# A change to a kernel

A Trainium2 kernel in Tile for eight cores. Each change is traced through the code before it is run; then its result is given, and at the end why.

## The inputs

From the reference program:

~~~python
kernel_name = 'mk_macaron_d1_jaxref_r4_876934'
~~~

The reference program's inputs, by name, type and shape, before any split over the cores:

~~~text
L0_attn_x: bfloat16 [2, 2048, 256]
L0_attn_W1_q: bfloat16 [512, 64]
L0_attn_W2_q: bfloat16 [512, 64]
L0_attn_W1_k: bfloat16 [256, 64]
L0_attn_W2_k: bfloat16 [256, 64]
L0_attn_W_v: bfloat16 [256, 256]
L0_attn_b_v: bfloat16 [256]
L0_attn_W_o: bfloat16 [256, 256]
L0_attn_b_o: bfloat16 [256]
L0_ffn_gate_w: bfloat16 [16, 256]
L0_ffn_gate_b: bfloat16 [16]
L0_ffn_We1: bfloat16 [16, 256, 128]
L0_ffn_be1: bfloat16 [16, 128]
L0_ffn_We2: bfloat16 [16, 128, 256]
L0_ffn_be2: bfloat16 [16, 256]
L0_ffn_We3: bfloat16 [16, 256, 128]
L0_ffn_be3: bfloat16 [16, 128]
L0_ffn_ws1: bfloat16 [256, 256]
L0_ffn_bs1: bfloat16 [256]
L0_ffn_ws2: bfloat16 [256, 256]
L0_ffn_bs2: bfloat16 [256]
L0_ffn_ws3: bfloat16 [256, 256]
L0_ffn_bs3: bfloat16 [256]
~~~

## The kernel

This version passes the check below.

~~~python
import numpy as np
import ml_dtypes
import concourse.bass as bass
import concourse.tile as tile
from concourse import mybir
BF = mybir.dt.bfloat16
F32 = mybir.dt.float32
AF = mybir.ActivationFunctionType
ALU = mybir.AluOpType
AX = mybir.AxisListType.X
ET = mybir.EngineType
PAIRS = [(0, 1), (0, 2), (0, 3), (1, 2), (1, 3), (2, 3)]
JSIGN = [1, -1, 1, 1, -1, 1]
GROUPS8 = [list(range(8))]
C0, C1 = 272, 256
def input_shard_spec():
    return {"L0_attn_x": ("core_a", None, None)}
def head_of(g, cq):
    jp, ip = g // 2, g % 2
    jj, ii = cq // 2, cq % 2
    return 4 * (2 * jp + jj) + 2 * ip + ii
def const_tables():
    bf = np.zeros((128, 128 * 3 + 1024 + 256), np.float32)
    bf[:, 0:128] = np.eye(128)
    row = np.arange(128)
    grp = np.where(row % 32 < 24, (row // 32) * 4 + (row % 32) // 6, -1 - row)
    bf[:, 128:256] = (grp[:, None] == grp[None, :]) * (grp[:, None] >= 0)
    bf[:, 256:384] = np.where(row[None, :] >= row[:, None], 3.0e38, 0.0)
    for wk, perm in ((0, False), (1, True)):
        sel = np.zeros((128, 4, 128), np.float32)
        for j in range(4):
            for i in range(4):
                for cc in range(6):
                    a, b = PAIRS[5 - cc if perm else cc]
                    roles = [(0, a), (1, b), (0, b), (1, a)]
                    if perm and JSIGN[cc] < 0:
                        roles = roles[2:] + roles[:2]
                    for ty, (s, f) in enumerate(roles):
                        sel[64 * s + 16 * j + 4 * i + f, ty, 32 * j + 6 * i + cc] = 1.0
        bf[:, 384 + 512 * wk:896 + 512 * wk] = sel.reshape(128, 512)
    for ip in range(2):
        for cq in range(4):
            for d in range(16):
                src = 16 * (4 * (cq // 2) + 2 * ip + cq % 2) + d
                bf[src, 1408 + 128 * ip + 32 * cq + d] = 1.0
    f = np.zeros((128, 144), np.float32)
    q = row % 32
    for i in range(4):
        f[:, i] = ((q >= 6 * i) & (q < 6 * i + 6)) * 6.0 ** -0.5
    f[:, 4:8] = 1.0
    f[:, 4] = 0.0
    f[:, 8] = q == 24
    f[:, 9] = 1e-5
    f[:, 10] = 0.5 * 17 * np.log(2.0)
    f[:, 11:15] = row[:, None] == 32 * np.arange(4)[None, :] + 16
    f[:, 16:144] = np.eye(128)
    return bf.astype(ml_dtypes.bfloat16), f
class K:
    def __init__(self, tc, ins, outs, ctx):
        self.tc, self.nc = tc, tc.nc
        self.ins = {k[3:]: v for k, v in ins.items()}
        self.out = outs[0]
        nc = tc.nc
        self.pid = nc.partition_id()
        self.r = nc.snap(self.pid % 4)
        self.b4 = (self.pid // 4) * 4
        P = lambda name, bufs, **kw: ctx.enter_context(tc.tile_pool(name=name, bufs=bufs, **kw))
        self.cst = P("cst", 1)
        self.wk = P("wk", 2)
        self.exq = P("exq", 4)
        self.ps = P("ps", 2, space=bass.MemoryType.PSUM)
    def psA(self):
        return self.ps.tile([128, 2, 512], F32, name="A", tag="A", bufs=2)
    def psO(self):
        return self.ps.tile([128, 512], F32, name="O", tag="O", bufs=1)
    def psM(self, dt=F32):
        return self.ps.tile([128, 512 if dt == F32 else 1024], dt, name="M", tag="M", bufs=3)
    def load(self):
        nc, I, c = self.nc, self.ins, self.cst
        x, r = I["attn_x"], self.r
        bfn, fn = const_tables()
        cb_d = nc.inline_tensor(bfn, name="cstb_dram")
        cf_d = nc.inline_tensor(fn, name="cstf_dram")
        self.xc = c.tile([128, 4, 256], BF, name="xc")
        self.xh = c.tile([128, 256], BF, name="xh")
        nc.vector.memset(self.xh[:], 0.0)
        x4 = x[0].rearrange("(T m r i) d -> T r m i d", m=4, r=4, i=32)
        ld = lambda eng, T: eng.dma_start(out=self.xc[:, T, :], in_=x4[T, bass.ds(r, 1)].rearrange("o m i d -> (o m) i d"))
        ld(nc.sync, 0)
        ld(nc.scalar, 1)
        nc.sync.dma_start(
            out=self.xh[1:16, :],
            in_=x[0, 127:127 + 15 * 128, :].rearrange("(m t) d -> m t d", t=128)[:, bass.ds(r * 32, 1), :].rearrange("m o d -> m (o d)"),
        )
        nc.scalar.dma_start(out=self.xh[0:1, :], in_=x[0][bass.ds((r * 32 + 127) % 128, 1), :])
        ld(nc.sync, 2)
        ld(nc.scalar, 3)
        self.tab(False)
        cb = c.tile([128, 1664], BF, name="cstb")
        cf = c.tile([128, 144], F32, name="cstf")
        nc.gpsimd.dma_start(out=cb[:, 0:384], in_=cb_d[:, 0:384])
        nc.gpsimd.dma_start(out=cf[:], in_=cf_d[:, :])
        self.gnat = c.tile([16, 256], BF, name="gnat")
        nc.scalar.dma_start(out=self.gnat[:], in_=I["ffn_gate_w"][:, :])
        self.gb = c.tile([128, 16], BF, name="gb")
        nc.scalar.dma_start(out=self.gb[:], in_=I["ffn_gate_b"].rearrange("(o e) -> o e", o=1).broadcast_to([128, 16]))
        self.ident, self.G, self.tri = cb[:, 0:128], cb[:, 128:256], cb[:, 256:384]
        self.selq, self.selk = cb[:, 384:896], cb[:, 896:1408]
        self.selo = [cb[:, 1408:1536], cb[:, 1536:1664]]
        self.im, self.hm4, self.e24 = cf[:, 0:4], cf[:, 4:8], cf[:, 8:9]
        self.eps, self.lnsc, self.dsel, self.identf = cf[:, 9:10], cf[:, 10:11], cf[:, 11:15], cf[:, 16:144]
        self.bst = c.tile([36, 128], BF, name="bst")
        nc.sync.dma_start(out=self.bst[0:16, :], in_=I["ffn_be1"][:, :])
        nc.sync.dma_start(out=self.bst[16:32, :], in_=I["ffn_be3"][:, :])
        nc.gpsimd.dma_start(out=self.bst[32:34, :], in_=I["ffn_bs1"].rearrange("(s i) -> s i", s=2))
        nc.gpsimd.dma_start(out=self.bst[34:36, :], in_=I["ffn_bs3"].rearrange("(s i) -> s i", s=2))
        nc.gpsimd.dma_start(out=cb[:, 384:1664], in_=cb_d[:, 384:1664])
        self.wnat = c.tile([128, 3, 2, 128], BF, name="wnat")
        for s, nm in ((0, "W1"), (1, "W2")):
            nc.gpsimd.dma_start(out=self.wnat[:, 2, :, 64 * s:64 * s + 64], in_=I[f"attn_{nm}_k"].rearrange("(p k) e -> p k e", k=2))
            for h in range(2):
                nc.gpsimd.dma_start(out=self.wnat[:, h, :, 64 * s:64 * s + 64],
                                    in_=I[f"attn_{nm}_q"][256 * h:256 * h + 256].rearrange("(p k) e -> p k e", k=2))
        self.wo = c.tile([128, 2, 256], BF, name="wo")
        nc.gpsimd.dma_start(out=self.wo[:], in_=I["attn_W_o"].rearrange("(k p) e -> p k e", k=2))
        self.ws1 = c.tile([128, 2, 256], BF, name="ws1")
        self.ws3 = c.tile([128, 2, 256], BF, name="ws3")
        self.ws2 = c.tile([128, 2, 256], BF, name="ws2")
        nc.sync.dma_start(out=self.ws1[:], in_=I["ffn_ws1"].rearrange("(p k) i -> p k i", k=2))
        nc.sync.dma_start(out=self.ws3[:], in_=I["ffn_ws3"].rearrange("(p k) i -> p k i", k=2))
        self.w1, self.w3, self.w2 = [], [], []
        for q in range(4):
            for nm, lst in (("1", self.w1), ("3", self.w3)):
                t = c.tile([128, 4, 2, 128], BF, name=f"w{nm}_{q}")
                nc.sync.dma_start(out=t[:], in_=I["ffn_We" + nm][4 * q:4 * q + 4].rearrange("e (p k) i -> p e k i", k=2))
                lst.append(t)
            if q == 0:
                nc.sync.dma_start(out=self.ws2[:], in_=I["ffn_ws2"].rearrange("(s p) d -> p s d", s=2))
            t = c.tile([128, 4, 256], BF, name=f"w2_{q}")
            nc.sync.dma_start(out=t[:], in_=I["ffn_We2"][4 * q:4 * q + 4].rearrange("e i d -> i e d"))
            self.w2.append(t)
        self.be2a = c.tile([128, 256], BF, name="be2a")
        nc.vector.memset(self.be2a[:], 0.0)
        nc.sync.dma_start(out=self.be2a[0:16, :], in_=I["ffn_be2"][:, :])
        nc.sync.dma_start(out=self.be2a[16:17, :], in_=I["ffn_bs2"].rearrange("(o d) -> o d", o=1))
        self.wv = c.tile([128, 2, 256], BF, name="wv")
        nc.sync.dma_start(out=self.wv[:], in_=I["attn_W_v"].rearrange("(p k) e -> p k e", k=2))
        self.bv = c.tile([128, 2, 1], BF, name="bv")
        nc.sync.dma_start(out=self.bv[:], in_=I["attn_b_v"].rearrange("(k p o) -> p k o", k=2, o=1))
        self.bo = c.tile([128, 2], BF, name="bo")
        nc.sync.dma_start(out=self.bo[:], in_=I["attn_b_o"].rearrange("(p k) -> p k", k=2))
        self.cbt = [c.tile([128, 5, 128], BF, name=f"cbt{w}") for w in range(2)]
        self.warm = c.tile([128, 512], BF, name="warm")
        nc.vector.memset(self.warm[:], 0.0)
        self.ones = c.tile([128, 128], BF, name="ones")
        nc.vector.memset(self.ones[:], 1.0 / 256.0)
        nc.vector.memset(self.cbt[0][:], 0.0)
        nc.vector.memset(self.cbt[0][:, :, 16:17], 1.0)
        for i in range(16):
            wp = self.psA()
            nc.tensor.matmul(wp[:, 0, 0:512], lhsT=self.ones[:], rhs=self.warm[:], start=True, stop=True)
        self.va = []
        for ch in range(2):
            va = c.tile([128, 8, 16, 32], BF, name=f"va{ch}")
            nc.gpsimd.memset(va[:], 0.0)
            nc.gpsimd.memset(va[:, :, :, 16:17], 1.0)
            self.va.append(va)
        nc.gpsimd.memset(self.cbt[1][:], 0.0)
        nc.gpsimd.memset(self.cbt[1][:, :, 16:17], 1.0)
    def prep_ffn(self):
        nc, c = self.nc, self.cst
        self.gT = c.tile([128, 2, 16], BF, name="gT")
        pt = self.psM(BF)
        for k in range(2):
            nc.tensor.transpose(pt[:, 16 * k:16 * k + 16], self.gnat[:, k::2], self.ident[0:16, 0:16])
        nc.vector.tensor_copy(self.gT[:].rearrange("p k e -> p (k e)"), pt[:, 0:32])
        pt = self.psM(BF)
        nc.tensor.transpose(pt[:, 0:36], self.bst[:, :], self.ident[0:36, 0:36])
        self.bias = c.tile([128, 36], F32, name="bias")
        nc.vector.tensor_copy(self.bias[:], pt[:, 0:36])
        self.mask = c.tile([128, 32], BF, name="mask")
        nc.vector.tensor_copy(self.mask[:], self.tri[:, bass.ds(self.r * 32, 32)])
        self.hm = c.tile([128, 1], F32, name="hm")
        nc.vector.tensor_copy(self.hm[:], self.hm4[:, bass.ds(self.r, 1)])
    def prep_attn(self):
        nc, c = self.nc, self.cst
        self.W = []
        for w in range(3):
            Wt = c.tile([128, 2, 4, 128], BF, name=f"Wext{w}")
            pt = self.psM(BF)
            for k in range(2):
                nc.tensor.transpose(pt[:, 128 * k:128 * k + 128], self.wnat[:, w, k, :], self.ident)
            nt = self.wk.tile([128, 256], BF, name="natT", tag="natT")
            nc.scalar.copy(nt[:], pt[:, 0:256])
            for k in range(2):
                pm = self.psM()
                nc.tensor.matmul(pm[:], lhsT=nt[:, 128 * k:128 * k + 128], rhs=self.selk if w == 2 else self.selq, start=True, stop=True)
                nc.scalar.copy(Wt[:, k].rearrange("p a b -> p (a b)"), pm[:])
            self.W.append(Wt)
        self.wop = c.tile([128, 4, 256], BF, name="wop")
        for g in range(4):
            pm = self.psM()
            nc.tensor.matmul(pm[:, 0:256], lhsT=self.selo[g % 2], rhs=self.wo[:, g // 2, :], start=True, stop=True)
            nc.scalar.copy(self.wop[:, g, :], pm[:, 0:256])
        pt = self.psM()
        for kc in range(2):
            for hc in range(2):
                nc.tensor.matmul(pt[:, kc:kc + 1], lhsT=self.wo[:, hc, kc::2], rhs=self.bv[:, hc, :],
                                 start=(hc == 0), stop=(hc == 1))
        self.bot = c.tile([128, 2], F32, name="bot")
        nc.vector.tensor_tensor(self.bot[:], pt[:, 0:2], self.bo[:], ALU.add)
    def tab(self, silu):
        self.nc.scalar.preload_act_table_set("silu_and_others" if silu else "natural_log_exp_and_others")
    def ln1(self):
        nc, wk, c = self.nc, self.wk, self.cst
        st = c.tile([128, 5, 6], F32, name="l1st")
        mv = c.tile([128, 5, 2], F32, name="l1mv")
        rs = c.tile([128, 5], F32, name="l1rs")
        nb = c.tile([128, 5], F32, name="l1nb")
        src = [self.xh[:]] + [self.xc[:, t, :] for t in range(4)]
        for t in range(5):
            nc.vector.bn_stats(st[:, t, :], src[t])
            nc.vector.bn_aggr(mv[:, t, :], st[:, t, :])
        nc.scalar.activation(rs[:], mv[:, :, 1], AF.Ln, bias=self.eps)
        nc.scalar.activation(rs[:], rs[:], AF.Exp, scale=-0.5)
        nc.vector.scalar_tensor_tensor(nb[:], mv[:, :, 0], -1.0, rs[:], ALU.mult, ALU.mult)
        self.xT = c.tile([128, 2, 528], BF, name="xT")
        self.xn1 = c.tile([128, 2, 528], BF, name="xn1")
        xt = c.tile([128, 5, 256], BF, name="l1x")
        for t in range(5):
            nc.vector.tensor_scalar(xt[:, t, :], src[t], rs[:, t:t + 1], nb[:, t:t + 1], ALU.mult, ALU.add)
        for dst, get in ((self.xn1, lambda t: xt[:, t, :]), (self.xT, lambda t: src[t])):
            for t in range(5):
                w = 16 if t == 0 else 128
                o = 0 if t == 0 else 128 * t - 112
                pt = self.psM(BF)
                for k in range(2):
                    nc.tensor.transpose(pt[:, w * k:w * k + w], get(t)[0:w, k::2], self.ident[0:w, 0:w])
                eng = nc.vector.tensor_copy if dst is self.xn1 else nc.scalar.copy
                eng(dst[:, :, o:o + w], pt[:, 0:2 * w].rearrange("p (k t) -> p k t", k=2))
    def ln_T(self, xb, xsrc, n, name, bg=False):
        nc = self.nc
        mean = self.psM()
        for k in range(2):
            nc.tensor.matmul(mean[:, 0:n], lhsT=self.ones[:], rhs=xb[:, k, :], start=(k == 0), stop=(k == 1))
        d = self.wk.tile([128, 2 * 272], F32, name="ln_d", tag="ln_d", bufs=1)[:, 0:2 * n].rearrange("p (k t) -> p k t", k=2)
        nc.vector.tensor_tensor(d, xsrc, mean[:, 0:n].unsqueeze(1).broadcast_to([128, 2, n]), ALU.subtract)
        sq = self.wk.tile([128, 2 * 272], BF, name="ln_sq", tag="ln_sq", bufs=1)[:, 0:2 * n].rearrange("p (k t) -> p k t", k=2)
        if bg:
            nc.vector.tensor_tensor(sq, d, d, ALU.mult)
        else:
            yield
            nc.scalar.activation(sq, d, AF.Square)
        var = self.psM()
        for k in range(2):
            nc.tensor.matmul(var[:, 0:n], lhsT=self.ones[:], rhs=sq[:, k, :], start=(k == 0), stop=(k == 1))
        for _ in range(3 if bg else 1):
            yield
        rs = self.wk.tile([128, 272], F32, name="ln_rs", tag="ln_rs", bufs=1)[:, 0:n]
        nc.scalar.activation(rs, var[:, 0:n], AF.Ln, bias=self.eps)
        nc.scalar.activation(rs, rs, AF.Exp, scale=-0.5)
        xn = self.cst.tile([128, 2, n], BF, name=name)
        nc.vector.tensor_tensor(xn[:], d, rs.unsqueeze(1).broadcast_to([128, 2, n]), ALU.mult)
        self.xn = xn
    def gate(self, xn, n, cbt, nm, bg=False):
        nc, wk = self.nc, self.wk
        starts = list(range(n % 128, n, 128))
        if n % 128:
            starts = [0] + starts
        NT = len(starts)
        lg = self.psM()
        for ti, s in enumerate(starts):
            for k in range(2):
                nc.tensor.matmul(lg[:, 16 * ti:16 * ti + 16], lhsT=xn(k)[:, s:s + 128], rhs=self.gT[:, k, :],
                                 start=(ti == 0 and k == 0), stop=(k == 1), skip_group_check=True)
        T = lambda nm_, *sh: wk.tile([128, NT, *sh], F32, name=nm_, tag=f"{nm_}{NT}", bufs=1)
        V = nc.vector
        b16 = lambda ap: ap.unsqueeze(2).broadcast_to([128, NT, 16])
        lg3 = lg[:, 0:16 * NT].rearrange("p (t e) -> p t e", e=16)
        mx = T("g_mx")
        V.reduce_max(mx[:], lg3, axis=AX)
        ex = T("g_ex", 16)
        V.tensor_tensor(ex[:], lg3, b16(mx[:]), ALU.subtract)
        if bg:
            yield
            yield
        nc.scalar.activation(ex[:], ex[:], AF.Exp)
        sm = T("g_sm")
        V.reduce_sum(sm[:], ex[:], axis=AX)
        V.reciprocal(sm[:], sm[:])
        pr = T("g_pr", 16)
        V.tensor_tensor(pr[:], ex[:], b16(sm[:]), ALU.mult)
        sc = T("g_sc", 16)
        V.tensor_tensor(sc[:], pr[:], self.gb[:].unsqueeze(1).broadcast_to([128, NT, 16]), ALU.add)
        s2 = sc[:].rearrange("p t (g h f) -> p (t g) h f", h=2, f=2)
        m2 = T("g_m2", 4, 2)[:].rearrange("p t g h -> p (t g) h")
        a2 = T("g_a2", 4, 2)[:].rearrange("p t g h -> p (t g) h")
        V.tensor_tensor(m2, s2[:, :, :, 0], s2[:, :, :, 1], ALU.max)
        V.tensor_tensor(a2, s2[:, :, :, 0], s2[:, :, :, 1], ALU.add)
        t1 = T("g_t1", 4)[:].rearrange("p t g -> p (t g)")
        gs = T("g_gs", 4)[:].rearrange("p t g -> p (t g)")
        V.tensor_tensor(t1, m2[:, :, 0], m2[:, :, 1], ALU.add)
        V.tensor_tensor(gs, a2[:, :, 0], a2[:, :, 1], ALU.max)
        V.tensor_tensor(gs, gs, t1, ALU.max)
        g2 = gs.rearrange("p (t h f) -> p t h f", h=2, f=2)
        M = T("g_M", 2)
        mm = T("g_mm", 2)
        V.tensor_tensor(M[:], g2[:, :, :, 0], g2[:, :, :, 1], ALU.max)
        V.tensor_tensor(mm[:], g2[:, :, :, 0], g2[:, :, :, 1], ALU.min)
        th = T("g_th")
        th2 = T("g_th2")
        V.tensor_tensor(th[:], M[:, :, 0], M[:, :, 1], ALU.min)
        V.tensor_tensor(th2[:], mm[:, :, 0], mm[:, :, 1], ALU.max)
        V.tensor_tensor(th[:], th[:], th2[:], ALU.max)
        kp = T("g_kp", 4)
        V.tensor_tensor(kp[:], gs.rearrange("p (t g) -> p t g", g=4), th[:].unsqueeze(2).broadcast_to([128, NT, 4]), ALU.is_ge)
        V.tensor_scalar(kp[:], kp[:], -1.0, 1e30, ALU.add, ALU.mult)
        sc4 = sc[:].rearrange("p t (g f) -> p (t g) f", f=4)
        V.tensor_tensor(sc4, sc4, kp[:].rearrange("p t g -> p (t g)").unsqueeze(2).broadcast_to([128, NT * 4, 4]), ALU.add)
        t8 = T("g_t8", 8)
        for ti in range(NT):
            V.max(t8[:, ti, :], sc[:, ti, :])
        V.tensor_tensor(sc[:], sc[:], t8[:, :, 1:2].broadcast_to([128, NT, 16]), ALU.is_ge)
        V.tensor_tensor(cbt[:, 0:NT, 0:16], sc[:], pr[:], ALU.mult)
        cT = self.cst.tile([128, n], BF, name=f"cT{nm}")
        pt = self.psM(BF)
        for ti, s in enumerate(starts):
            nc.tensor.transpose(pt[:, 128 * ti:128 * ti + 128], cbt[:, ti, :], self.ident)
        h = n % 128
        if h:
            V.tensor_copy(cT[:, 0:h], pt[:, 0:h])
        V.tensor_copy(cT[:, h:n], pt[:, 128 * NT - (n - h):128 * NT])
        cdr = nc.dram_tensor(f"cdr{nm}", [16, n], BF)
        nc.sync.dma_start(out=cdr[:, :], in_=cT[0:16, :])
        parts = [(C0, 528)] if n == 528 else [(0, n)]
        self.cB = [None] if n == 528 else []
        for a, b in parts:
            cB = self.cst.tile([128, 16 * 272], BF, name=f"cB{nm}_{a}", tag="cB0" if nm == "g2" or (nm == "g1" and a == 0) else "cB1")
            cB = cB[:, 0:16 * (b - a)].rearrange("p (e t) -> p e t", e=16)
            nc.sync.dma_start(out=cB, in_=cdr[:, a:b].unsqueeze(0).broadcast_to([128, 16, b - a]))
            self.cB.append(cB)
        self.cT = cT
    def experts(self, e):
        if e < 16:
            q, f = e // 4, e % 4
            return (lambda k: self.w1[q][:, f, k, :], lambda k: self.w3[q][:, f, k, :], lambda k: self.w2[q][:, f, k::2],
                    self.bias[:, e:e + 1], self.bias[:, 16 + e:17 + e])
        s = e - 16
        return (lambda k: self.ws1[:, k, 128 * s:128 * s + 128], lambda k: self.ws3[:, k, 128 * s:128 * s + 128],
                lambda k: self.ws2[:, s, k::2], self.bias[:, 32 + s:33 + s], self.bias[:, 34 + s:35 + s])
    ORDER = [16, 17] + list(range(16))
    def y_tiles(self, n):
        if n <= 256:
            t = self.psM()
            return [t[:, 0:n], t[:, 256:256 + n]], True
        return [self.psO()[:, 0:n], self.psM()[:, 0:n]], False
    def w2_mm(self, y, shared, e, first, g):
        W2 = self.experts(e)[2]
        for k in range(2):
            self.nc.tensor.matmul(y[k], lhsT=W2(k), rhs=g, start=first and (k == 0 or not shared), stop=False, skip_group_check=True)
    def w2_end(self, y, cT):
        for k in range(2):
            self.nc.tensor.matmul(y[k], lhsT=self.be2a[:, k::2], rhs=cT, start=False, stop=True, skip_group_check=True)
    def ffn_direct(self, xn, n, cT, cB):
        nc, wk = self.nc, self.wk
        y, shared = self.y_tiles(n)
        ws = []
        if cB is not None:
            WB = self.cst.tile([128, 18 * 256], BF, name="f_wb", tag="hb3")
        for e in self.ORDER:
            W1, W3, _, b1, b3 = self.experts(e)
            h = self.psA()
            for hi, W in ((0, W1), (1, W3)):
                for k in range(2):
                    nc.tensor.matmul(h[:, hi, 0:n], lhsT=W(k), rhs=xn(k), start=(k == 0), stop=(k == 1))
            s1 = wk.tile([128, 272], BF, name="f_s", tag="f_s", bufs=3)[:, 0:n]
            nc.scalar.activation(s1, h[:, 0, 0:n], AF.Silu, bias=b1)
            if cB is None:
                w = wk.tile([128, 272], BF, name="f_w", tag="f_w", bufs=4)[:, 0:n]
            else:
                w = WB[:, 256 * len(ws):256 * len(ws) + 256]
            nc.vector.scalar_tensor_tensor(w, h[:, 1, 0:n], b3, s1, ALU.add, ALU.mult)
            ws.append(w)
            if e < 16:
                g = wk.tile([128, 272], BF, name="f_g", tag="f_g", bufs=3)[:, 0:n]
                if cB is None:
                    cp = self.psM()
                    nc.tensor.matmul(cp[:, 0:n], lhsT=self.ident[:, e:e + 1].broadcast_to([128, 128]), rhs=cT, start=True, stop=True)
                    cs = wk.tile([128, 272], BF, name="f_c", tag="f_c", bufs=3)[:, 0:n]
                    nc.scalar.copy(cs, cp[:, 0:n])
                    nc.vector.tensor_tensor(g, w, cs, ALU.mult)
                else:
                    nc.vector.tensor_tensor(g, w, cB[:, e, :], ALU.mult)
            else:
                g = w
            self.w2_mm(y, shared, e, e == 16, g)
        self.w2_end(y, cT)
        return y
    def fb_h(self, xn, cB, wide):
        nc = self.nc
        n = 256
        H1 = self.cst.tile([128, 18 * 256], BF, name="fb_h1", tag="hb1")[:].rearrange("p (e t) -> p e t", e=18)
        H3 = self.cst.tile([128, 18 * 256], BF, name="fb_h3", tag="hb3")[:].rearrange("p (e t) -> p e t", e=18)
        self.H13 = H1, H3
        t = None
        for i, e in enumerate(self.ORDER):
            W1, W3, _, b1, b3 = self.experts(e)
            if wide:
                if i % 2 == 0:
                    t = self.psA()
                h = t[:, i % 2, :]
            else:
                h = self.psM()[:]
            for hi, W in ((0, W1), (1, W3)):
                for k in range(2):
                    nc.tensor.matmul(h[:, 256 * hi:256 * hi + n], lhsT=W(k), rhs=xn(k), start=(k == 0 and hi == 0),
                                     stop=(k == 1), skip_group_check=True)
            if wide:
                nc.scalar.activation(H1[:, i, :], h[:, 0:n], AF.Identity, bias=b1)
            else:
                nc.vector.tensor_scalar(H1[:, i, :], h[:, 0:n], b1, None, ALU.add)
            if e < 16:
                nc.vector.scalar_tensor_tensor(H3[:, i, :], h[:, 256:256 + n], b3, cB[:, e, :], ALU.add, ALU.mult)
            else:
                nc.vector.tensor_scalar(H3[:, i, :], h[:, 256:256 + n], b3, None, ALU.add)
            yield
    def fb_silu(self):
        nc = self.nc
        H1, H3 = self.H13
        self.tab(True)
        for a in range(0, 18, 9):
            nc.scalar.activation(H1[:, a:a + 9, :], H1[:, a:a + 9, :], AF.Silu)
        self.tab(False)
        for a in range(0, 18, 3):
            (nc.gpsimd if a % 2 else nc.vector).tensor_tensor(H3[:, a:a + 3, :], H1[:, a:a + 3, :], H3[:, a:a + 3, :], ALU.mult)
    def fb_w2(self, cT):
        H3 = self.H13[1]
        y, shared = self.y_tiles(256)
        for i, e in enumerate(self.ORDER):
            self.w2_mm(y, shared, e, e == 16, H3[:, i, :])
            if i % 3 == 2:
                yield
        self.w2_end(y, cT)
        self.y = y
    def resid(self, y, x, n, nm, bg=False):
        nc = self.nc
        x2 = self.cst.tile([128, 2, n], F32, name=nm)
        xb = self.wk.tile([128, 2 * 272], BF, name="r_b", tag="r_b")[:, 0:2 * n].rearrange("p (k t) -> p k t", k=2)
        for k in range(2):
            nc.vector.scalar_tensor_tensor(x2[:, k, :], y[k], 0.5, x[:, k, :], ALU.mult, ALU.add)
            if bg:
                nc.gpsimd.tensor_copy(xb[:, k, :], x2[:, k, :])
            else:
                nc.scalar.copy(xb[:, k, :], x2[:, k, :])
        return x2, xb
    def ext_norm(self, srcs, out, bg=False):
        nc, wk = self.nc, self.wk
        nt = len(srcs) * 2
        pr = []
        for hi in range(2):
            p = self.psM()
            for half in range(2):
                a = 0
                for (Wt, xs) in srcs:
                    for k in range(2):
                        nc.tensor.matmul(p[:, 256 * half:256 * half + 256], lhsT=Wt[:, k, 2 * hi + half, :], rhs=xs(k),
                                         start=(a == 0 and half == 0), stop=(a == nt - 1), skip_group_check=True)
                        a += 1
            a = wk.tile([128, 256], F32, name="e_a", tag="e_a", bufs=2)
            if not bg:
                yield
            (nc.vector.tensor_copy if bg else nc.scalar.copy)(a[:], p[:, 0:256])
            m = wk.tile([128, 256], F32, name="e_m", tag="e_m", bufs=2)
            nc.vector.tensor_tensor(m[:], a[:], p[:, 256:512], ALU.mult)
            pr.append(m)
        L = wk.tile([128, 256], F32, name="e_L", tag="e_L", bufs=1)
        nc.vector.tensor_tensor(L[:], pr[0][:], pr[1][:], ALU.subtract)
        sq = wk.tile([128, 256], BF, name="e_sq", tag="e_sq", bufs=2)
        if bg:
            nc.vector.tensor_tensor(sq[:], L[:], L[:], ALU.mult)
        else:
            yield
            nc.scalar.activation(sq[:], L[:], AF.Square)
        n2 = self.psM()
        nc.tensor.matmul(n2[:, 0:256], lhsT=self.G, rhs=sq[:], start=True, stop=True)
        rn = wk.tile([128, 256], F32, name="e_rn", tag="e_rn", bufs=1)
        nc.vector.tensor_scalar(rn[:], n2[:, 0:256], 1e-24, 2.0 ** 17, ALU.max, ALU.mult)
        for _ in range(5 if bg else 1):
            yield
        nc.scalar.activation(rn[:], rn[:], AF.Ln)
        nc.scalar.activation(rn[:], rn[:], AF.Exp, scale=-0.5, bias=self.lnsc)
        nc.vector.tensor_tensor(out, L[:], rn[:], ALU.mult)
    def qkv_send(self, c, xn, bg=False):
        nc, tc, wk = self.nc, self.tc, self.wk
        h = 16 if c == 0 else 0
        pay = self.cst.tile([128, 768], BF, name=f"pay{c}")
        xo = xn[:, :, h:h + 256]
        nc.gpsimd.tensor_copy(pay[:, 256:768].rearrange("p (k t) -> p k t", k=2), xo)
        xs = lambda k: xn[:, k, h:h + 256]
        yield from self.ext_norm([(self.W[2], xs)], pay[:, 0:256], bg)
        recv = self.cst.tile([128, 6144], BF, name=f"recv{c}", tag=f"r{c}")[:].rearrange("p (s f) -> p s f", s=8)
        with tc.collective(replica_groups=GROUPS8, shared_outs=[recv], sems=1) as cc:
            (s,) = cc.sems
            cc.remote_dma_broadcast_einops(recv, pay[:], remote_sem=s, repeat="R p f -> S p R f")
            cc.wait_inc(s, 16, acquire=[recv])
        self.recv = recv
    def q_ext(self, c, xn, bg=False):
        nc, wk = self.nc, self.wk
        h = 16 if c == 0 else 0
        xs = lambda k: xn[:, k, h:h + 256]
        if c == 0:
            self.halo = self.cst.tile([128, 2, 16], BF, name="halo")
            nc.vector.tensor_copy(self.halo[:], xn[:, :, 0:16])
            nc.vector.tensor_scalar(self.halo[:, :, 0:1], self.halo[:, :, 0:1], self.hm[:], None, ALU.mult)
        xp = wk.tile([128, 2, 8, 32], BF, name="xp", tag="xp", bufs=1)
        for k in range(2):
            nc.vector.tensor_copy(xp[:, k, :, 1:32], xs(k).rearrange("p (m i) -> p m i", i=32)[:, :, 0:31])
        nc.vector.tensor_copy(xp[:, :, :, 0], self.halo[:, :, 8 * c:8 * c + 8])
        lq = wk.tile([128, 256], F32, name="lq", tag="lq", bufs=1)
        yield from self.ext_norm([(self.W[0], xs), (self.W[1], lambda k: xp[:, k].rearrange("p m i -> p (m i)"))], lq[:], bg)
        qp = self.cst.tile([128, 4, 256], BF, name=f"qp{c}")
        for i in range(4):
            (nc.gpsimd if bg else nc.vector).tensor_scalar(qp[:, i, :], lq[:], self.im[:, i:i + 1], None, ALU.mult)
        self.qp[c] = qp
    def kv_recv(self, c, recv):
        nc = self.nc
        kT = self.cst.tile([128, 8, 4, 32], BF, name=f"kT{c}")
        xa = self.cst.tile([128, 2, 8, 4, 32], BF, name=f"xa{c}", tag="xa")
        src = recv[:, bass.ds(self.b4, 4), :]
        nc.vector.tensor_scalar(kT[:], src[:, :, 0:256].rearrange("p r (m i) -> p m r i", i=32), self.e24, None, ALU.add)
        for k in range(2):
            nc.vector.tensor_copy(xa[:, k], src[:, :, 256 + 256 * k:512 + 256 * k].rearrange("p r (m i) -> p m r i", i=32))
        va = self.va[c]
        for mp in range(4):
            pv = self.psM()
            for mi in range(2):
                for k in range(2):
                    nc.tensor.matmul(pv[:, 256 * mi:256 * mi + 256], lhsT=xa[:, k, 2 * mp + mi].rearrange("p r i -> p (r i)"), rhs=self.wv[:, k, :],
                                     start=(k == 0 and mi == 0), stop=(k == 1), skip_group_check=True)
            nc.vector.tensor_copy(va[:, 2 * mp:2 * mp + 2, :, 0:16], pv[:].rearrange("p (m h d) -> p m h d", m=2, d=16))
        return kT
    def attn(self, c):
        nc, wk = self.nc, self.wk
        qp = self.qp[c]
        at = self.cst.tile([128, 4, 256], BF, name=f"at{c}")
        self.at = at
        d = 8 * c
        packs = [[m] for m in range(d)] + [[d], [d + 1, d + 7], [d + 2, d + 6], [d + 3, d + 5], [d + 4]]
        steps = [(g, ms) for gp in range(2) for part in (packs[:d], packs[d:]) for g in (2 * gp, 2 * gp + 1) for ms in part]
        N = len(steps)
        Ss, Ps, Os = {}, {}, {}
        def widths(ms):
            o = 0
            for m in ms:
                q0 = max(0, 32 * (m - d))
                yield m, q0, 256 - q0, o
                o += 256 - q0
        def scores(i):
            g, ms = steps[i]
            jp, ip = g // 2, g % 2
            S = Ss[i] = self.psA()
            for m, q0, n, o in widths(ms):
                for jj in range(2):
                    j = 2 * jp + jj
                    nc.tensor.matmul(S[:, jj, 2 * o:2 * o + 2 * n].rearrange("p (a q) -> p a q", a=2),
                                     lhsT=self.kT[m // 8][32 * j:32 * j + 32, m % 8].rearrange("p r i -> p (r i)"),
                                     rhs=qp[32 * j:32 * j + 32, 2 * ip:2 * ip + 2, q0:256], start=True, stop=True)
        def expo(i):
            g, ms = steps[i]
            S = Ss.pop(i)
            w = 2 * sum(n for _, _, n, _ in widths(ms))
            P = Ps[i] = self.exq.tile([128, 2, 512], BF, name="P", tag="P")
            nc.scalar.activation(P[:, :, 0:w], S[:, :, 0:w], AF.Exp)
            for m, q0, n, o in widths(ms):
                if m >= d:
                    pv = P[:, :, 2 * o:2 * o + 2 * n].rearrange("p a (b q) -> p a b q", b=2)[:, :, :, 0:32]
                    nc.vector.tensor_tensor(pv, pv, self.mask[:].unsqueeze(1).unsqueeze(1).broadcast_to([128, 2, 2, 32]), ALU.min)
        def pv(i):
            g, ms = steps[i]
            P = Ps.pop(i)
            if ms is packs[0] and g % 2 == 0:
                Os[0] = self.psO()
            O = Os[0][:, 256 * (g % 2):256 * (g % 2) + 256]
            for m, q0, n, o in widths(ms):
                for cq in range(4):
                    nc.tensor.matmul(O[32 * cq:32 * cq + 32, q0:256], lhsT=self.va[m // 8][:, m % 8, head_of(g, cq), :],
                                     rhs=P[:, cq // 2, 2 * o + n * (cq % 2):2 * o + n * (cq % 2) + n],
                                     start=(m == 0 and g % 2 == 0), stop=(ms is packs[-1] and m == ms[-1]),
                                     tile_position=(0, 32 * cq), skip_group_check=True)
            if ms is packs[-1]:
                Ob = wk.tile([128, 256], F32, name="Ob", tag="Ob")
                nc.vector.tensor_copy(Ob[:], O)
                db = self.psM()
                for t in range(2):
                    nc.tensor.matmul(db[:, 256 + 4 * t:260 + 4 * t], lhsT=Ob[:, 128 * t:128 * t + 128], rhs=self.dsel,
                                     start=(t == 0), stop=True, skip_group_check=True)
                rd = wk.tile([128, 8], F32, name="rd", tag="rd")
                nc.vector.reciprocal(rd[:], db[:, 256:264])
                rb = wk.tile([128, 256], F32, name="rb", tag="rb", bufs=1)
                nc.vector.tensor_copy(rb[:].rearrange("p (t d) -> p t d", d=32), rd[:].unsqueeze(2).broadcast_to([128, 8, 32]))
                for t in range(2):
                    nc.tensor.matmul(db[:, 128 * t:128 * t + 128], lhsT=rb[:, 128 * t:128 * t + 128],
                                     rhs=self.identf, start=False, stop=True, skip_group_check=True)
                nc.vector.tensor_tensor(at[:, g, :], Ob[:], db[:, 0:256], ALU.mult)
        scores(0)
        scores(1)
        for i in range(N):
            expo(i)
            if i + 2 < N:
                scores(i + 2)
            if i >= 1:
                pv(i - 1)
            yield
        pv(N - 1)
    def out_proj(self, c, at, x2):
        nc = self.nc
        h = 16 if c == 0 else 0
        x3 = self.cst.tile([128, 2, 256], F32, name=f"x3_{c}")
        for k in range(2):
            po = self.psM()
            for g in range(4):
                nc.tensor.matmul(po[:, 0:256], lhsT=self.wop[:, g, k::2], rhs=at[:, g, :], start=(g == 0), stop=(g == 3))
            nc.vector.scalar_tensor_tensor(x3[:, k, :], po[:, 0:256], self.bot[:, k:k + 1], x2[:, k, h:h + 256], ALU.add, ALU.add)
        xb = self.wk.tile([128, 2 * 272], BF, name="r_b", tag="r_b")[:, 0:512].rearrange("p (k t) -> p k t", k=2)
        nc.vector.tensor_copy(xb, x3[:])
        return x3, xb
    def finish(self, c, y, x3):
        nc, tc = self.nc, self.tc
        x4 = self.wk.tile([128, 2, 256], BF, name="x4", tag="x4", bufs=1)
        for k in range(2):
            nc.vector.scalar_tensor_tensor(x4[:, k, :], y[k], 0.5, x3[:, k, :], ALU.mult, ALU.add)
        ob = self.cst.tile([128, 2, 128, 2], BF, name=f"ob{c}")
        pt = self.psM(BF)
        for t in range(2):
            for k in range(2):
                nc.tensor.transpose(pt[:, 256 * t + 128 * k:256 * t + 128 * k + 128], x4[:, k, 128 * t:128 * t + 128], self.ident)
        for t in range(2):
            nc.vector.tensor_copy(ob[:, t].rearrange("p d k -> p k d"), pt[:, 256 * t:256 * t + 256].rearrange("p (k d) -> p k d", k=2))
        ev = self.cst.tile([128, 6144], BF, name=f"ev{c}", tag="r0" if c else "r1")[:, 0:4096].rearrange("p (s f) -> p s f", s=8)
        obf = ob[:].rearrange("p t d k -> p (t d k)")
        with tc.collective(replica_groups=GROUPS8, shared_outs=[ev], sems=1) as cc:
            (s,) = cc.sems
            cc.remote_dma_broadcast_einops(ev, obf, remote_sem=s, repeat="R p f -> S p R f")
            cc.wait_inc(s, 16, acquire=[ev])
        o6 = self.out.rearrange("b (t m r i) d -> t b m i r d", t=4, m=4, r=4, i=32)
        for b in range(2):
            for t in range(2):
                for m in range(4):
                    eng = nc.sync if (c == 0 or m % 2 == 0) else nc.scalar
                    eng.dma_start(out=o6[2 * c + t, b, m], in_=ev[32 * m:32 * m + 32, 4 * b:4 * b + 4, 256 * t:256 * t + 256])
    def chain0(self, xb, x2, recv):
        yield from self.ln_T(xb, x2[:], C0, "xn2_0")
        xn = self.xn
        yield from self.qkv_send(0, xn)
        recv[0] = self.recv
        yield from self.q_ext(0, xn)
    def bg_first(self, xb, x2, recv):
        yield from self.ln_T(xb, x2[:], 256, "xn2_1", bg=True)
        xn = self.xn
        yield from self.q_ext(1, xn, bg=True)
        yield from self.qkv_send(1, xn, bg=True)
        recv[1] = self.recv
    def bg_second(self, recv):
        yield
        x3, xb = self.out_proj(0, self.at0, self.x2[0])
        yield
        yield from self.ln_T(xb, x3[:], 256, "xn3_0", bg=True)
        xn = self.xn
        yield
        yield from self.gate(lambda k: xn[:, k, :], 256, self.cbt[1], "g2", bg=True)
        cT, cB = self.cT, self.cB[0]
        yield
        self.kT[1] = self.kv_recv(1, recv[1])
        for _ in range(5):
            yield
        yield from self.fb_h(lambda k: xn[:, k, :], cB, False)
        yield
        yield
        self.fb_silu()
        yield
        yield from self.fb_w2(cT[:])
        yield
        self.finish(0, self.y, x3)
    @staticmethod
    def drain(gen):
        for _ in gen:
            pass
    def run(self):
        nc, tc = self.nc, self.tc
        self.qp, self.kT, self.x2 = {}, {}, {}
        with tc.manual_schedule(engines={ET.Activation}):
            self.load()
            self.body()
    def body(self):
        self.prep_ffn()
        self.ln1()
        self.prep_attn()
        self.drain(self.gate(lambda k: self.xn1[:, k, :], 528, self.cbt[0], "g1"))
        cT1, cB1 = self.cT, self.cB
        recv = {}
        self.tab(True)
        y = self.ffn_direct(lambda k: self.xn1[:, k, 0:C0], C0, cT1[:, 0:C0], None)
        self.tab(False)
        x2, xb = self.resid(y, self.xT[:, :, 0:C0], C0, "x2_0")
        self.x2[0] = x2
        fbh = self.fb_h(lambda k: self.xn1[:, k, C0:528], cB1[1], True)
        for _ in self.chain0(xb, x2, recv):
            next(fbh, None)
            next(fbh, None)
        self.drain(fbh)
        self.fb_silu()
        self.drain(self.fb_w2(cT1[:, C0:528]))
        x2, xb = self.resid(self.y, self.xT[:, :, C0:528], 256, "x2_1", bg=True)
        self.x2[1] = x2
        self.kT[0] = self.kv_recv(0, recv[0])
        bg = self.bg_first(xb, x2, recv)
        for _ in self.attn(0):
            next(bg, None)
        self.at0 = self.at
        self.drain(bg)
        bg = self.bg_second(recv)
        for _ in self.attn(1):
            next(bg, None)
        at1 = self.at
        self.drain(bg)
        x3, xb = self.out_proj(1, at1, self.x2[1])
        self.drain(self.ln_T(xb, x3[:], 256, "xn3_1"))
        xn = self.xn
        self.drain(self.gate(lambda k: xn[:, k, :], 256, self.cbt[0], "g3"))
        self.tab(True)
        y = self.ffn_direct(lambda k: xn[:, k, :], 256, self.cT[:], self.cB[0])
        self.finish(1, y, x3)
def kernel(tc, ins, outs):
    import contextlib
    with contextlib.ExitStack() as ctx:
        K(tc, ins, outs, ctx).run()
~~~

## The check

Each version is built for the chip and then run in the instruction-level simulator with its race detector on. The run must end, and the outputs must be finite and agree with the reference within bounds. A version can fail by a data race, a semaphore race, a deadlock, NaN or inf, wrong values, a read of memory that it has not written, or a refusal by the build. The simulator fills memory that was never written with NaN and refuses most reads of bytes that still belong to an earlier tile. Tile gives a tile its slot at its first write; tiles of one tag take their slots in the order in which the code first writes them, while other ready work may be reordered; a deadlock over slots is found when the kernel is built.

## Change 1, to the kernel above

~~~diff
--- before.py
+++ after.py
@@ -388,9 +388,9 @@
                     nc.tensor.matmul(cp[:, 0:n], lhsT=self.ident[:, e:e + 1].broadcast_to([128, 128]), rhs=cT, start=True, stop=True)
                     cs = wk.tile([128, 272], BF, name="f_c", tag="f_c", bufs=3)[:, 0:n]
                     nc.scalar.copy(cs, cp[:, 0:n])
-                    nc.vector.tensor_tensor(g, w, cs, ALU.mult)
+                    nc.gpsimd.tensor_tensor(g, w, cs, ALU.mult)
                 else:
-                    nc.vector.tensor_tensor(g, w, cB[:, e, :], ALU.mult)
+                    nc.gpsimd.tensor_tensor(g, w, cB[:, e, :], ALU.mult)
             else:
                 g = w
             self.w2_mm(y, shared, e, e == 16, g)
@@ -648,19 +648,13 @@
                 for m in range(4):
                     eng = nc.sync if (c == 0 or m % 2 == 0) else nc.scalar
                     eng.dma_start(out=o6[2 * c + t, b, m], in_=ev[32 * m:32 * m + 32, 4 * b:4 * b + 4, 256 * t:256 * t + 256])
-    def chain0(self, xb, x2, recv):
-        yield from self.ln_T(xb, x2[:], C0, "xn2_0")
+    def chain(self, c, xb, x2, n, recv):
+        yield from self.ln_T(xb, x2[:], n, f"xn2_{c}")
         xn = self.xn
-        yield from self.qkv_send(0, xn)
-        recv[0] = self.recv
-        yield from self.q_ext(0, xn)
-    def bg_first(self, xb, x2, recv):
-        yield from self.ln_T(xb, x2[:], 256, "xn2_1", bg=True)
-        xn = self.xn
-        yield from self.q_ext(1, xn, bg=True)
-        yield from self.qkv_send(1, xn, bg=True)
-        recv[1] = self.recv
-    def bg_second(self, recv):
+        yield from self.qkv_send(c, xn)
+        recv[c] = self.recv
+        yield from self.q_ext(c, xn)
+    def bg_second(self):
         yield
         x3, xb = self.out_proj(0, self.at0, self.x2[0])
         yield
@@ -670,7 +664,6 @@
         yield from self.gate(lambda k: xn[:, k, :], 256, self.cbt[1], "g2", bg=True)
         cT, cB = self.cT, self.cB[0]
         yield
-        self.kT[1] = self.kv_recv(1, recv[1])
         for _ in range(5):
             yield
         yield from self.fb_h(lambda k: xn[:, k, :], cB, False)
@@ -699,26 +692,20 @@
         cT1, cB1 = self.cT, self.cB
         recv = {}
         self.tab(True)
-        y = self.ffn_direct(lambda k: self.xn1[:, k, 0:C0], C0, cT1[:, 0:C0], None)
+        ch = []
+        for c, (a, b) in enumerate(((0, C0), (C0, 528))):
+            y = self.ffn_direct(lambda k: self.xn1[:, k, a:b], b - a, cT1[:, a:b], cB1[c])
+            self.x2[c], xb = self.resid(y, self.xT[:, :, a:b], b - a, f"x2_{c}", bg=c == 0)
+            ch.append(self.chain(c, xb, self.x2[c], b - a, recv))
         self.tab(False)
-        x2, xb = self.resid(y, self.xT[:, :, 0:C0], C0, "x2_0")
-        self.x2[0] = x2
-        fbh = self.fb_h(lambda k: self.xn1[:, k, C0:528], cB1[1], True)
-        for _ in self.chain0(xb, x2, recv):
-            next(fbh, None)
-            next(fbh, None)
-        self.drain(fbh)
-        self.fb_silu()
-        self.drain(self.fb_w2(cT1[:, C0:528]))
-        x2, xb = self.resid(self.y, self.xT[:, :, C0:528], 256, "x2_1", bg=True)
-        self.x2[1] = x2
+        while ch:
+            ch = [g for g in ch if next(g, 0) is None]
         self.kT[0] = self.kv_recv(0, recv[0])
-        bg = self.bg_first(xb, x2, recv)
-        for _ in self.attn(0):
-            next(bg, None)
+        for i, _ in enumerate(self.attn(0)):
+            if i == 5:
+                self.kT[1] = self.kv_recv(1, recv[1])
         self.at0 = self.at
-        self.drain(bg)
-        bg = self.bg_second(recv)
+        bg = self.bg_second()
         for _ in self.attn(1):
             next(bg, None)
         at1 = self.at
~~~

### Trace

1. The diff, in order.
 - `ffn_direct`: two `g` products move from `nc.vector` to `nc.gpsimd`; operands `w`, `cs`, `cB[:, e, :]`, tag `f_g`.
 - `chain0` and `bg_first` become one generator `chain(c, xb, x2, n, recv)`: `ln_T`, `qkv_send`, `q_ext`, all with `bg` False.
 - `bg_second`: loses `recv` and its `kv_recv(1, ...)`.
 - `body`: both chunks go through `ffn_direct`; two chains are collected in `ch`, then stepped round-robin; `kv_recv(1, ...)` moves into `attn(0)` at step 5. Tags touched include `ln_d`, `ln_sq`, `ln_rs`, `e_a`, `e_m`, `e_L`, `e_rn`, `xp`, `lq`, `r_b`, `hb3`, `M`, `A`, `O`.

2. The GpSimd products. `w`, `cs` and `g` come from `wk`, `cB` from `cst`; all are SBUF and bf16. The Trainium skill on PSUM says GpSimd cannot touch PSUM, and `cs` is the SBUF copy of `cp`, written by `nc.scalar.copy(cs, cp[:, 0:n])`. The operands are legal. Tile tracks the reads and writes across engines, so `w2_mm` still follows `g`.

3. Arguments of `ffn_direct`. For n = 528 `gate` sets `self.cB = [None]` and appends one tile for (272, 528). So `cB1[0]` is None and `cB1[1]` is 256 wide. Trip c=0: n=272, `w` from `f_w`, the broadcast matmul path. Trip c=1: n=256, `WB` of 18*256, slices of 256, `cB[:, e, :]` of 256. Shapes agree. The lambda over `a`, `b` is used inside the same trip, so late binding does no harm. In `resid`, `bg=c == 0` only chooses the engine of the copy.

4. `hb3` and `r_b`. `WB` is written before the later `fb_h` tile and after nothing else of that tag, with equal size. `r_b` has the pool's 2 buffers; chain 0 and chain 1 hold one each, and the next `r_b` comes in `out_proj(0)`, after both chains are drained. No shortage shows.

5. The moved `kv_recv`. `attn(0)` has d=0, packs of 5, g of 4, hence 20 steps, and i reaches 5. `recv[1]` is set by the chain before the loop `while ch` ends, since `next(g, 0)` returns None at each yield and 0 at the end. `kT[1]` exists before `attn(1)`. `ev0` uses tag `r1`, later than the reads of `recv[1]`. This closes.

6. The round-robin by hand. Both generators are in `ln_T` with `bg` False, which yields twice.
 - Round 1, chain 0: mean matmuls, `d` (write of `ln_d`), `ln_sq` tile named, yield.
 - Round 1, chain 1: mean matmuls, its own `d`, yield.
 - Round 2, chain 0: `nc.scalar.activation(sq, d, AF.Square)`, var matmuls, yield.
 - Round 2, chain 1: the same Square, var matmuls, yield.
 - Round 3, chain 0: Ln, Exp into `rs`, then `nc.vector.tensor_tensor(xn[:], d, rs...)`, and on into `qkv_send`.
 - Round 3, chain 1: the same.

7. Question: do two live `ln_d` tiles fit? The line is `tag="ln_d", bufs=1`, so one slot. Chain 0's `d` takes it in round 1. Its last reader is chain 0's `xn` multiply, traced in round 3. Chain 1's `d` can be written only after that multiply. On VectorE alone that could be settled by reordering: the multiply of chain 0 may be issued ahead of chain 1's subtract, as ready work may be moved. So the DVE order does not by itself make a cycle.

8. What the multiply of chain 0 needs: `rs`, written by `nc.scalar.activation(rs, rs, AF.Exp, scale=-0.5)` in round 3. Where does that stand on ScalarE? `run` wraps everything in `tc.manual_schedule(engines={ET.Activation})`, whose name and argument say that ScalarE keeps the order in which the code issues it. That order is Square0, Square1, Ln0, Exp0, Ln1, Exp1. The Trainium skill on PSUM states that ScalarE's queue is strict FIFO, so a waiting Square1 holds everything behind it.

9. Following the waits. Square1 reads chain 1's `d`, so it waits for that subtract. The subtract waits for the sole `ln_d` slot. The slot waits for chain 0's `xn` multiply. The multiply waits for Exp0. Exp0 stands behind Square1 on ScalarE. The five edges close into a ring with no timing in it.

10. A second ring at `ln_sq`, also `bufs=1`: Square1 writes the slot that var0's matmuls read. Those follow Square0 only and precede Square1 in the code, so this slot frees itself. Only `ln_d` binds in `ln_T`; `ln_rs` is written in round 3, and chain 0's multiply comes before chain 1's Ln in the code, so it frees too.

11. Could the base have avoided this by the same means? There, `chain0` was interleaved only with `fb_h`, which takes no `ln_d`, and `bg_first` ran afterwards inside `attn(0)`. Never two `ln_T` generators were open together. The change is what opens the second one.

12. Later places, briefly. `ext_norm` with both chains open has `e_L` and `e_rn` at one buffer: `L` of chain 0 is read by the final multiply after a yield, while chain 1's `L` is written and its Square issued on ScalarE before chain 0's Ln. The same pattern of one slot and fixed ScalarE order recurs there. PSUM `M` with 3 buffers is taken by short-lived tiles in `ln_T`, so no further ring is needed for the finding.

13. Weighing. The operands, shapes and the moved `kv_recv` hold. The `ln_d` ring is met first and does not depend on schedule, given ScalarE's manual order. Slots are settled while the kernel is built, so the cycle is expected there, before any value is computed. The forecast is a deadlock over the single `ln_d` slot between the two interleaved chains.

Verdict before the run: it deadlocks (chance of passing: 4 in 100).

### Result

The version deadlocked.

~~~text
concourse.bass_interp.DeadlockException: Deadlock detected!
Tile ln_d_988 (needed by I-989, InstTensorTensor from kernel.py::247) is waiting for a slot of tag 'ln_d' (without tag= or offset=, a tile's tag is its name) of pool 'wk' (bufs=1); all of that tag's slots are held by ln_d_982.
If the tiles on a line above must be live at the same time, raise bufs= for their tag or give some of them another tag.
Core 0, ins I-995, InstActivation from kernel.py::253 deadlocked waiting for instruction I-989, InstTensorTensor from kernel.py::247 to complete in instruction I-995
Core 0, ins I-997, InstMatmult from kernel.py::256 deadlocked waiting for instruction I-995, InstActivation from kernel.py::253 to complete in instruction I-997
Core 0, ins I-998, InstMatmult from kernel.py::256 deadlocked waiting for instruction I-995, InstActivation from kernel.py::253 to complete in instruction I-998
Core 0, ins I-998, InstMatmult from kernel.py::256 deadlocked waiting for instruction I-997, InstMatmult from kernel.py::256 to start in instruction I-998
Core 0, ins I-1000, InstActivation from kernel.py::260 deadlocked waiting for instruction I-995, InstActivation from kernel.py::253 to start in instruction I-1000
Core 0, ins I-1001, InstActivation from kernel.py::261 deadlocked waiting for instruction I-1000, InstActivation from kernel.py::260 to complete in instruction I-1001
Core 0, ins I-1003, InstTensorTensor from kernel.py::263 deadlocked waiting for instruction I-1001, InstActivation from kernel.py::261 to complete in instruction I-1003
Core 0, ins I-1005, InstTensorCopy from kernel.py::498 deadlocked waiting for instruction I-1003, InstTensorTensor from kernel.py::263 to complete in instruction I-1005
Core 0, ins I-1007, InstMatmult from kernel.py::466 deadlocked waiting for instruction I-1003, InstTensorTensor from kernel.py::263 to complete in instruction I-1007
Core 0, ins I-1007, InstMatmult from kernel.py::466 deadlocked waiting fo
~~~

## Trying a fix

Steps 7 to 9 found it: I-989's `ln_d_988` waits for `ln_d_982`, with Square I-995 ahead of Ln I-1000 and multiply I-1003. A repair must also separate `e_L`, `e_rn`, `e_m` and `xp` lifetimes; a six-yield lead does so without further SBUF, which several extra buffers would take.

~~~diff
--- before.py
+++ after.py
@@ -699,4 +699,6 @@
             ch.append(self.chain(c, xb, self.x2[c], b - a, recv))
         self.tab(False)
+        for _ in range(6):
+            next(ch[0])
         while ch:
             ch = [g for g in ch if next(g, 0) is None]
~~~

Chain 0 finishes `ln_T` and reaches its sixth yield alone; its key multiply then precedes chain 1's first step. Chain 0's last `e_L` use comes just before chain 1's first `e_L` write, and `e_m`, `e_rn` and `xp` separate too. At most two `M` tiles stay live. Slot waits then point backward. The remaining risk is two collectives issued before either receive buffer is read, which the deadlock may have hidden; it seems modest. Chance of passing: 85 in 100.

The patched version passed the check.

The run confirms that a six-yield lead ends the deadlock and that nothing hidden behind it fails the check. The patched version was not run on a chip. The patch cures the fault. It gives up part of the overlap: chain 0 goes to its sixth yield alone, and chain 1 finishes alone after chain 0 ends. Whether a shorter lead would pass, and which of `e_L`, `e_rn`, `e_m` and `xp` needed it, no run shows.

## Why change 1 failed

The deciding rule comes from the code, which fixes ScalarE's order with `tc.manual_schedule(engines={ET.Activation})`, and from the message, which reports every slot of the tag held: a wait for a slot must not depend on an instruction that the fixed order puts behind one that waits, directly or through others, for that slot. Before the change `chain0` was drained before `bg_first` began, so two `ln_T` were never open together.

On a chip. The build stops while the instructions are being ordered, so no program exists and nothing reaches a chip.

The trace in hindsight. The forecast was right, by the reported cause; steps 7 to 9 decided it.

Step 2's "`w`, `cs` and `g` come from `wk`" is false where `cB` is given: there `w` is a slice of `WB`, which comes from `cst`. It is still SBUF and bf16, so the operands stay legal.

Step 4's "after nothing else of that tag" holds for chunk 1's `WB` only. `ffn_direct` takes `hb3` twice, for chunk 1 and again for the last chunk, where it follows the `hb3` tile of `fb_h`.

Step 8 took the meaning of `manual_schedule` from its name; the message, where I-1000 waits for I-995 to start, bears it out.

Step 12's ring on `e_L` was not run alone; in the patched version chain 0's last use of that tag precedes chain 1's first. The step passes over `e_m`: in lockstep chain 0's second tile would be a third live one for two slots, by the code. `lq` is written and read after the last yield, so one slot serves it. By the code step 12 is wrong to give `e_rn` the same pattern: chain 1's first ScalarE use of it is its Ln, which stands behind chain 0's Ln and Exp, so the slot frees as that of `ln_rs` does. The try's "must also separate" is therefore too strong for `e_rn`. Whether `xp` would have blocked stays open.

To carry over. When two generators that were drained one after the other are stepped in turn, list each tag whose tiles live across a yield, count the live tiles against its `bufs`, and check whether an engine with a manual order reaches the second generator's use of that tag before the instruction that lets the first tile's last reader run. Check also whether the last readers of the tiles that hold the slots need a tile that still waits for one, as with `e_m`: that blocks in any order.
